# A change to a kernel

A Trainium2 kernel in raw Bass. Each change is traced through the code before it is run; then its result is given, and at the end why.

## The inputs

From the reference program:

~~~python
kernel_name = 'mk_metaformer_d1_conv_nchw768_r4_93a065'
~~~

The reference program's inputs, by name, type and shape:

~~~text
x: float32 [8, 192, 16, 16]
L0_conv_Wq: float32 [192, 192]
L0_conv_Wk: float32 [192, 192]
L0_conv_Wv: float32 [192, 192]
L0_conv_Wb: float32 [192, 12]
L0_conv_Wo: float32 [192, 192]
L0_ffn_gate_w: float32 [8, 192]
L0_ffn_gate_b: float32 [8]
L0_ffn_w_fc: float32 [8, 768, 192]
L0_ffn_b_fc: float32 [8, 768]
L0_ffn_w_proj: float32 [8, 192, 768]
L0_ffn_b_proj: float32 [8, 192]
~~~

## The kernel

This version passes the check below. Parts that the changes do not touch are left out, as marked.

~~~python
from contextlib import ExitStack
import concourse.bass as bass
from concourse import mybir
B, C, L = 8, 192, 256
TP = 128
NT = B * L // TP
H, D, CH = 12, 16, 16
NC = L // CH
HC = C // 2
KVW = 2 * H * D
QBW = H * D + H
E, HID = 8, 768
# ... lines 13 to 27 left out
CW = HM0 + C // 3
# ... lines 29 to 31 left out
INVERSE = {4: (0, 4), 5: (4, 8), 6: (8, 12), 7: (12, 15)}
LH = H // HS
ONE = 1
WSCALE = 64.0
GSCALE = 1024.0
SPILL = 2 * TP
def program(nc, x, consts, wqkvb, wo, gate, wfc, bias, wproj, out):
# ... lines 39 to 42 left out
    with ctx:
        def sb(name, shape, dt=f32):
            return ctx.enter_context(nc.sbuf_tensor(name, shape, dt))
        semaphores = []
        early = ctx.enter_context(ExitStack())
        held_by = [ctx]
        def sem(name):
            semaphores.append(held_by[0].enter_context(nc.semaphore(name)))
            return semaphores[-1]
        s_cst = sem("s_cst")
# ... lines 53 to 62 left out
        cst = sb("cst", [128, CW])
        ident = cst[:, ID0:ID0 + 128]
        x_sb = sb("x_sb", [128, NT, C])
# ... lines 66 to 100 left out
        def sbb(name, shape, dt=f32):
            return bridge.enter_context(nc.sbuf_tensor(name, shape, dt))
# ... lines 103 to 118 left out
        def load_lanes(eng, lanes, q, done):
            for g in range(HS):
                eng.dma_start(lanes[LP * g:LP * g + LP, :, :, :].rearrange("p i h j -> p i (h j)"),
                              d_n[8 * q:8 * q + 8, :, :].rearrange("t (c i) w -> (t c) i w", i=CH)
                              [:, :, g * LH * CH:(g + 1) * LH * CH]).then_inc(done, 16)
        lanes_in = [half[:, first:last, :].rearrange("p e n -> p (e n)")[:, 0:2 * LH * CH * CH].bitcast(f32)
                    .rearrange("p (i h j) -> p i h j", i=CH, h=LH)
                    for half, first, last in ((pjh, 0, 3), (pjl, E - 3, E))]
        inverses = [lanes_in[1], last_m]
        def load_inverse(eng, c):
            at = c % (NT // QT) * B
            for g in range(HS):
                eng.dma_start(mtc[c % DEEP][:, g * LH:(g + 1) * LH, :].rearrange("p h j -> p (h j)"),
                              inverses[c // (NT // QT)][LP * g + at:LP * g + at + B, :, :, :]
                              .rearrange("p i h j -> p i (h j)")).then_inc(ld_m[c % DEEP], 16)
        def load_kv(eng, c):
            eng.dma_start(kvt[c % DEEP][:, :, :].rearrange("p h d -> p (h d)"), d_kv[c, :, :]).then_inc(ld_kv[c % DEEP], 16)
        def load_q(eng, c):
            eng.dma_start(qt[c % DEEP][:, :, :].rearrange("p h d -> p (h d)"), d_q[c, :, :]).then_inc(ld_q[c % DEEP], 16)
        def load_p(eng, c):
            eng.dma_start(pt[c % DEEP][:, :, :].rearrange("p h i -> p (h i)"), d_pt[c, :, :]).then_inc(ld_p[c % DEEP], 16)
        def eliminate(eng, math, lane_n, lane_m, m, done, first):
            rows, w = CH - 1 - m, m + 1
            pr = prod[:, 0:rows * LH * w].rearrange("p (i h j) -> p i h j", i=rows, h=LH)
            below = lane_m[:, 0:w, :, m + 1:CH].rearrange("p j h i -> p i h j")
            if first + 2 * m > ONE:
                eng.wait_ge(done, first + 2 * m)
            math.tensor_tensor(
                pr, lane_n[:, m + 1:CH, :, m].unsqueeze(3).broadcast_to([128, rows, LH, w]),
                lane_m[:, 0:w, :, m].rearrange("p j h -> p h j").unsqueeze(1).broadcast_to([128, rows, LH, w]),
                ALU.mult).then_inc(done, 1)
            eng.wait_ge(done, first + 2 * m + 1)
            math.tensor_tensor(below, below, pr, ALU.subtract).then_inc(done, 1)
        held_by[0] = early
        PARTS = ((0, 4), (4, NT))
        s_x, s_w, s_wo = sem2("s_x"), sem("s_w"), sem("s_wo")
        s_bn, s_mv, s_sq, s_rs = sem("s_bn"), sem("s_mv"), sem("s_sq"), sem("s_rs")
        s_dv = sem("s_dv")
        s_eps = sem("s_eps")
        started = [0]
        def start_at_one(eng, end=None):
            end = len(semaphores) if end is None else end
            for s in semaphores[started[0]:end]:
                eng.sem_inc(s, ONE)
            started[0] = end
        def by_constant(eng, *values):
            for value in values:
                if not isinstance(value, int):
                    eng.compute_val(ONE + value)
            eng.wait_ge(s_cst, ONE + 16)
        def norm_statistics(chain, eps_done, lo, hi):
            me, mo = st_sb[:, lo:hi, 1], st_sb[:, lo:hi, 4]
            mn, ta, tb = mean[:, lo:hi], tmpa[:, lo:hi], tmpb[:, lo:hi]
            chain(nc.vector.tensor_tensor(mn, me, mo, ALU.add))
            chain(nc.vector.tensor_scalar(mn, mn, 0.5, None, ALU.mult))
            chain(nc.vector.tensor_tensor(ta, me, mn, ALU.subtract))
            chain(nc.vector.tensor_tensor(ta, ta, ta, ALU.mult))
            chain(nc.vector.tensor_tensor(tb, st_sb[:, lo:hi, 2], st_sb[:, lo:hi, 5], ALU.add))
            nc.vector.scalar_tensor_tensor(ta, tb, 1.0 / C, ta, ALU.mult, ALU.add).then_inc(eps_done, 1)
        with ExitStack() as mix:
            def sbm(name, shape, dt=f32):
                return mix.enter_context(nc.sbuf_tensor(name, shape, dt))
            tw = [sbm(f"tw{u}", [128, 2, C]) for u in range(2)]
            tTh = [sbm(f"tTh{u}", [HC, 2, 2, TP], f16) for u in range(2)]
            tTl = [sbm(f"tTl{u}", [HC, 2, 2, TP], f16) for u in range(2)]
            wqkvb_sb = sbm("wqkvb_sb", [HC, 2, KVW + QBW])
            wqh = sbm("wqh", [HC, 2, KVW + QBW], f16)
            wql = sbm("wql", [HC, 2, KVW + QBW], f16)
            kvw = [sbm(f"kvw{u}", [128, 2, H, 2 * D]) for u in range(2)]
            qw = [sbm(f"qw{u}", [128, 2, H, D]) for u in range(2)]
            qn = [sbm(f"qn{u}", [128, 2, H, 2 * D]) for u in range(2)]
            sqw = [sbm(f"sqw{u}", [128, 2, 2 * H, D]) for u in range(2)]
            ssw = [sbm(f"ssw{u}", [128, 2, 2 * H]) for u in range(2)]
            rnw = [sbm(f"rnw{u}", [128, 2, 2 * H]) for u in range(2)]
            kqT = [sbm(f"kqT{u}", [128, 3, 2, TP]) for u in range(2)]
            early_s = sbm("early_s", [1, 4])
            gm = sbm("gm", [128, 3, 4, 2 * CH])
            lane_n, lane_m = lanes_in
            t_ready, t_added, tT_filled, tT_out = sem("t_ready"), sem("t_added"), sem("tT_filled"), sem("tT_out")
            tT_high, wq_high, wq_low = sem("tT_high"), sem("wq_high"), sem("wq_low")
            kv_done, qb_done, kv_out, qb_out = sem("kv_done"), sem("qb_done"), sem("kv_out"), sem("qb_out")
            sn_done = sem("sn_done")
            sq_done, ss_done, bt_done, rn_done, qn_in = (sem("sq_done"), sem("ss_done"), sem("bt_done"),
                                                         sem("rn_done"), sem("qn_in"))
            kn_done = sem("kn_done")
            kT_filled, qT_filled, kT_out, qT_out = (sem("kT_filled"), sem("qT_filled"), sem("kT_out"),
                                                    sem("qT_out"))
            g_done, g_out, nb_in, n_ready = sem2("g_done"), sem("g_out"), sem("nb_in"), sem2("n_ready")
            st_kv, st_n, st_pt, st_q = sem2("st_kv"), sem2("st_n"), sem2("st_pt"), sem2("st_q")
            pads = sem("pads")
            def first_use(b):
                return isinstance(b, int) and b < 2
            def tT_bank(b):
                return 1 if isinstance(b, int) and b == 1 else 0
            def batch_steps(eng, step, before_last_two=None):
                with eng.Fori(0, B // 2 - 1) as r:
                    step(2 * r, 0, r, 2)
                    step(2 * r + 1, 1, r, 2)
                if before_last_two:
                    before_last_two()
                step(B - 2, 0, B // 2 - 1, 1)
                step(B - 1, 1, B // 2 - 1, 0)
            s_inv = sem("s_inv")
            ln_ld = sem("ln_ld")
# ... lines 223 to 229 stand in the diff
                        if part == 0:
# ... lines 231 to 236 stand in the diff
                        sp.dma_start(d_kv[ds(2 * b, 2), :, :].rearrange("t p c -> p t c"),
                                     kvw[u][:, :, :, :].rearrange("p t h d -> p t (h d)")).then_inc(st_kv[u], 16)
                        sp.dma_start(d_q[ds(2 * b, 2), :, :].rearrange("t p c -> p t c"),
                                     qw[u][:, :, :, :].rearrange("p t h d -> p t (h d)")).then_inc(st_q[u], 16)
                    def step(b, u, n, ahead):
                        for j in range(2):
                            if j and ahead:
                                store_kvq(b + 1, 1 - u, n + u)
                            by_constant(sp, b + 1)
                            sp.wait_ge(n_ready[j], ONE + b + 1)
                            sp.dma_start(d_n[ds(2 * b + j, 1), :, :].rearrange("t p c -> (t p) c"),
                                         nw[j][:, :, :, :].rearrange("p a r i -> p (a r i)")).then_inc(st_n[j] if b + 1 < B else end_n, 16)
                            sp.dma_start(d_pt[ds(2 * b + j, 1), :, :].rearrange("t p c -> (t p) c"),
                                         ptw[j][:, :, :, :].rearrange("p a r i -> p (a r i)")).then_inc(st_pt[j] if b + 1 < B else end_p, 16)
                    store_kvq(0, 0, 0)
                    for b in range(B):
                        if b + 1 == B:
                            sp.wait_ge(s_inv, ONE + 2 * (CH - 1))
                            for c in range(DEEP):
                                load_inverse(sp, c)
                        step(b, b % 2, b // 2, 2 if b + 2 < B else 1 if b + 1 < B else 0)
                        if b == 3:
                            for j in range(2):
                                sp.wait_ge(st_n[j], ONE + 16 * (b + 1))
                            load_lanes(sp, lane_n, 0, ln_ld)
                        if b == 5:
                            for c in range(DEEP):
                                load_kv(sp, c)
                                load_q(sp, c)
                                load_p(sp, c)
                    sp.wait_ge(s_wo, ONE + 16)
                    for u in range(2):
                        sp.wait_ge(st_kv[u], ONE + 16 * (B // 2))
                        sp.wait_ge(st_pt[u], ONE + 16 * (B - 1))
                        sp.wait_ge(st_n[u], ONE + 16 * (B - 1))
                        sp.wait_ge(st_q[u], ONE + 16 * (B // 2))
                @block.gpsimd
                def _(pool):
# ... lines 275 to 284 left out
                            nc.gpsimd.memset(lanes[:, j, :, j], 1.0).then_inc(pads, 1)
                    def residual(b, u):
                        pool.wait_ge(t_ready, ONE + b + 1)
                        nc.gpsimd.tensor_tensor(r_sb[:, ds(2 * b, 2), :], x_sb[:, ds(2 * b, 2), :],
                                                tw[u][:, :, :], ALU.add).then_inc(t_added, 1)
                    def squares(b, u):
                        pool.wait_ge(kv_out, ONE + 2 * b + 2)
                        pool.wait_ge(qb_out, ONE + 2 * b + 2)
                        pool.wait_ge(ss_done, ONE + b)
                        nc.gpsimd.tensor_tensor(sqw[u][:, :, 0:H, :], kvw[u][:, :, :, 0:D],
                                                kvw[u][:, :, :, 0:D], ALU.mult).then_inc(sq_done, 1)
                        nc.gpsimd.tensor_tensor(sqw[u][:, :, H:2 * H, :], qw[u][:, :, :, :],
                                                qw[u][:, :, :, :], ALU.mult).then_inc(sq_done, 1)
                    def step(b, u, n, ahead):
                        if ahead:
                            squares(b + 1, 1 - u)
                        if ahead == 2:
                            residual(b + 2, u)
                    def inverse(b):
                        lo, hi = INVERSE[b]
                        if lo == 0:
                            pool.wait_ge(pads, ONE + 2 + CH + 1)
                            pool.wait_ge(ln_ld, ONE + 16 * HS)
                        for m in range(lo, hi):
                            eliminate(pool, nc.gpsimd, lane_n, lane_m, m, s_inv, ONE)
                    residual(0, 0)
                    residual(1, 1)
                    squares(0, 0)
                    for q in range(QT):
                        unit_lanes(q)
                    with pool.Fori(0, B // 4) as r:
                        step(2 * r, 0, r, 2)
                        step(2 * r + 1, 1, r, 2)
                    for b in range(B // 2, B):
                        step(b, b % 2, b // 2, 2 if b + 2 < B else 1 if b + 1 < B else 0)
                        inverse(b)
                @block.scalar
                def _(act):
                    act.wait_ge(s_eps, ONE + 2)
                    def deviation(part):
                        lo, hi = PARTS[part]
                        act.wait_ge(s_mv, ONE + part + 1)
                        nc.scalar.activation(rstd[:, lo:hi], tmpa[:, lo:hi], ACT.Sqrt, bias=eps_c[:, 0:1])\
# ... lines 328 to 335 stand in the diff
                        act.wait_ge(tT_filled, ONE + b + 1)
                        if not first_use(b):
                            act.wait_ge(qb_done, ONE + 2 * b - 2)
                        nc.scalar.activation(tTh[u][:, :, :, :].rearrange("p a b n -> p (a b n)"),
                                             ps[0:HC, tT_bank(b), :], ACT.Copy).then_inc(tT_high, 1)
                    def out_kvq(b, u, n, parts=(0, 1)):
                        for j in parts:
                            act.wait_ge(kv_done, ONE + 2 * b + j + 1)
                            if j == 0 and b is not u:
                                act.wait_ge(st_kv[u], ONE + 16 * n)
                                act.wait_ge(kT_filled, ONE + 2 * b - 2)
                            nc.scalar.activation(kvw[u][:, j, :, :].rearrange("p h d -> p (h d)"),
                                                 ps[:, 2, 0:KVW], ACT.Silu, scale=1.0 / WSCALE).then_inc(kv_out, 1)
                            act.wait_ge(qb_done, ONE + 2 * b + j + 1)
                            if j == 0 and b is not u:
                                act.wait_ge(kn_done, ONE + b - 1)
                                act.wait_ge(st_q[u], ONE + 16 * n)
                            nc.scalar.activation(qw[u][:, j, :, :].rearrange("p h d -> p (h d)"),
                                                 ps[:, 3, 0:C], ACT.Silu, scale=1.0 / WSCALE)
                            nc.scalar.activation(beta[:, ds(2 * b + j, 1), :].rearrange("p t h -> p (t h)"),
                                                 ps[:, 3, C:QBW], ACT.Tanh, scale=0.5 / WSCALE).then_inc(qb_out, 1)
                    def lengths(b, u):
                        act.wait_ge(ss_done, ONE + b + 1)
                        if not first_use(b):
                            act.wait_ge(rn_done, ONE + b - 1)
                        nc.scalar.activation(rnw[u][:, :, :], ssw[u][:, :, :], ACT.Sqrt, bias=eps_c[:, 0:1])\
                            .then_inc(sn_done, 1)
                    def step(b, u, n, ahead):
                        for j in range(2):
                            act.wait_ge(g_done[j], ONE + b)
                            for k, (filled, taken) in enumerate(((kT_filled, kT_out), (qT_filled, qT_out))):
                                act.wait_ge(filled, ONE + 2 * b + j + 1)
                                nc.scalar.activation(kqT[j][:, :, k, :],
                                                     ps[:, 1 - k, 0:3 * TP].rearrange("p (a n) -> p a n", a=3),
                                                     ACT.Copy).then_inc(taken, 1)
                        if ahead:
                            lengths(b + 1, 1 - u)
                        if ahead == 2:
                            out_tT(b + 2, u)
                            nc.scalar.activation(early_s[:, 2:3], eps_c[0:1, 0:1], ACT.Silu)
                            out_kvq(b + 2, u, n + 1)
                    out_tT(0, 0)
                    out_tT(1, 1)
                    out_kvq(0, 0, 0)
                    out_kvq(1, 1, 0, (0,))
                    lengths(0, 0)
                    deviation(1)
                    nc.scalar.activation(early_s[:, 3:4], eps_c[0:1, 0:1], ACT.Silu)
                    out_kvq(1, 1, 0, (1,))
                    batch_steps(act, step)
                @block.vector
                def _(dve):
                    count = [0]
                    def chain(ins):
                        count[0] += 1
                        ins.then_inc(s_dv, 1)
                        dve.wait_ge(s_dv, ONE + count[0])
                    def moments(part):
                        lo, hi = PARTS[part]
                        dve.wait_ge(s_x[part], ONE + 16)
                        for t in range(lo, hi):
                            last = nc.vector.bn_stats(st_sb[:, t, :], x_sb[:, t, :])
                        last.then_inc(s_bn, 1)
                        dve.wait_ge(s_bn, ONE + part + 1)
                        norm_statistics(chain, s_mv, lo, hi)
                    def inverse_deviation(part):
                        lo, hi = PARTS[part]
                        dve.wait_ge(s_sq, ONE + part + 1)
# ... lines 404 to 411 stand in the diff
                        if not first_use(b):
                            dve.wait_ge(tT_filled, ONE + b - 1)
                            dve.wait_ge(t_added, ONE + b - 1)
                        for j in range(2):
                            last = nc.vector.tensor_scalar(tw[u][:, j, :],
                                                           x_sb[:, ds(2 * b + j, 1), :].rearrange("p t c -> p (t c)"),
                                                           mean[:, ds(2 * b + j, 1)], rstd[:, ds(2 * b + j, 1)],
                                                           ALU.subtract, ALU.mult)
                        last.then_inc(t_ready, 1)
                    def low_t(b, u):
                        dve.wait_ge(tT_high, ONE + b + 1)
                        if not first_use(b):
                            dve.wait_ge(qb_done, ONE + 2 * b - 2)
                        nc.vector.tensor_tensor(tTl[u][:, :, :, :].rearrange("p a b n -> p (a b n)"),
                                                ps[0:HC, tT_bank(b), :],
                                                tTh[u][:, :, :, :].rearrange("p a b n -> p (a b n)"), ALU.subtract)\
                            .then_inc(tT_out, 1)
                    def sums(b, u):
                        dve.wait_ge(sq_done, ONE + 2 * b + 2)
                        nc.vector.tensor_reduce(ssw[u][:, :, :], sqw[u][:, :, :, :], AX.X, ALU.add).then_inc(ss_done, 1)
                        nc.vector.tensor_scalar(beta[:, ds(2 * b, 2), :], beta[:, ds(2 * b, 2), :], 0.5, 0.5,
                                                ALU.mult, ALU.add).then_inc(bt_done, 1)
                    def norm(b, u):
                        dve.wait_ge(sn_done, ONE + b + 1)
                        nc.vector.reciprocal(rnw[u][:, :, :], rnw[u][:, :, :]).then_inc(rn_done, 1)
                        dve.wait_ge(rn_done, ONE + b + 1)
                        nc.vector.tensor_tensor(kvw[u][:, :, :, 0:D], kvw[u][:, :, :, 0:D],
                                                rnw[u][:, :, 0:H].unsqueeze(3).broadcast_to([128, 2, H, D]), ALU.mult)
                        nc.vector.tensor_tensor(qw[u][:, :, :, :], qw[u][:, :, :, :],
                                                rnw[u][:, :, H:2 * H].unsqueeze(3).broadcast_to([128, 2, H, D]), ALU.mult)\
                            .then_inc(qn_in, 1)
                        dve.wait_ge(qn_in, ONE + b + 1)
                        if not first_use(b):
                            dve.wait_ge(qT_filled, ONE + 2 * b - 2)
                        nc.vector.tensor_copy(qn[u][:, :, :, 0:D], qw[u][:, :, :, :]).then_inc(kn_done, 1)
                    def scores_out(b, j):
                        scores = ps[:, 4:8, 0:3 * 64].rearrange("p r (a s i) -> p a r s i", a=3, s=2)
                        dve.wait_ge(g_done[j], ONE + b + 1)
                        dve.wait_ge(st_pt[j], ONE + 16 * b)
                        dve.wait_ge(st_n[j], ONE + 16 * b)
                        nc.vector.tensor_tensor(
                            ptw[j][:, :, :, :], scores[:, :, :, 1, :],
                            cst[:, MU0:MU0 + 32].unsqueeze(1).unsqueeze(1).broadcast_to([128, 3, 4, 32]), ALU.mult)
                        nc.vector.tensor_tensor(
                            gm[:, :, :, :], scores[:, :, :, 0, :],
                            cst[:, MS0:MS0 + 32].unsqueeze(1).unsqueeze(1).broadcast_to([128, 3, 4, 32]), ALU.mult)\
                            .then_inc(g_out, 1)
                        dve.wait_ge(g_out, ONE + 2 * b + j + 1)
                        nc.vector.tensor_tensor(nw[j][:, :, :, :], gm[:, :, :, 0:CH], gm[:, :, :, CH:2 * CH], ALU.add)\
                            .then_inc(nb_in, 1)
                        dve.wait_ge(nb_in, ONE + 2 * b + j + 1)
                        nc.vector.tensor_tensor(
                            nw[j][:, :, :, :].rearrange("p a r i -> p (a r) i"),
                            nw[j][:, :, :, :].rearrange("p a r i -> p (a r) i"),
                            beta[:, ds(2 * b + j, 1), :].rearrange("p t h -> p (t h)").unsqueeze(2)
                            .broadcast_to([128, H, CH]), ALU.mult).then_inc(n_ready[j], 1)
                    def step(b, u, n, ahead):
                        if ahead == 2:
                            tokens(b + 2, u)
                        if ahead:
                            sums(b + 1, 1 - u)
                        dve.wait_ge(bt_done, ONE + b + 1)
                        scores_out(b, 0)
                        if ahead == 2:
                            low_t(b + 2, u)
                        if ahead:
                            norm(b + 1, 1 - u)
# ... lines 479 to 484 stand in the diff
                    sums(0, 0)
                    dve.wait_ge(pads, ONE + 2)
                    norm(0, 0)
                    inverse_deviation(1)
                    for b in range(B):
                        step(b, b % 2, b // 2, 2 if b + 2 < B else 1 if b + 1 < B else 0)
                @block.tensor
                def _(pe):
                    pe.wait_ge(s_cst, ONE + 16)
                    def token_transposes(b, u):
                        pe.wait_ge(t_ready, ONE + b + 1)
                        if not first_use(b):
                            pe.wait_ge(tT_out, ONE + b)
                            pe.wait_ge(qT_out, ONE + 2 * b - 2)
                        for j in range(2):
                            for hf in range(2):
                                q = 2 * j + hf
                                last = nc.tensor.transpose(ps[0:HC, tT_bank(b), q * TP:(q + 1) * TP],
                                                           tw[u][:, j, hf * HC:(hf + 1) * HC], ident)
                        last.then_inc(tT_filled, 1)
                    def products(bank, j, u, first, width):
                        k = 0
                        for hf in range(2):
                            for ts, ws in ((tTh, wqh), (tTl, wqh), (tTh, wql)):
                                last = nc.tensor.matmul(ps[:, bank, 0:width], ts[u][:, j, hf, :],
                                                        ws[:, hf, first:first + width], start=(k == 0), stop=(k == 5))
                                k += 1
                        return last
                    def project(b, u):
                        pe.wait_ge(tT_out, ONE + b + 1)
                        for j in range(2):
                            pe.wait_ge(kv_out, ONE + 2 * b + j)
                            products(2, j, u, 0, KVW).then_inc(kv_done, 1)
                            pe.wait_ge(qb_out, ONE + 2 * b + j)
                            products(3, j, u, KVW, QBW).then_inc(qb_done, 1)
                    def step(b, u, n, ahead):
                        pe.wait_ge(kn_done, ONE + b + 1)
                        for j in range(2):
                            for k, (src, filled, taken) in enumerate(((kvw[u], kT_filled, kT_out),
                                                                      (qn[u], qT_filled, qT_out))):
                                pe.wait_ge(taken, ONE + 2 * b + j)
                                if j == 0 and k == 1:
# ... lines 527 to 551 left out
                    pe.wait_ge(wq_low, ONE + 1)
# ... lines 553 to 555 left out
        with nc.Block() as block:
            @block.sync
            def _(sp):
                numbers = sorted(s.num for s in semaphores[1:])
# ... lines 560 to 576 left out
        with ExitStack() as scan:
            def sbs(name, shape, dt=f32):
                return scan.enter_context(nc.sbuf_tensor(name, shape, dt))
            def of(name):
                return ctx.enter_context(nc.semaphore(name))
# ... lines 582 to 594 left out
            fcs = [x_sb[:, :, :].rearrange("p t c -> p (t c)"), sbs("fcs1", [128, 3 * HID])]
# ... lines 596 to 608 left out
            def expert_in(eng, e):
                w = e % 2
                landed = fs_first if e == 1 else fs_ld[w]
                if e >= 2:
                    eng.wait_ge(fs_hi, 4 * (e - 1))
                    eng.wait_ge(fs_lo, 3 * (e - 1))
                eng.dma_start(fcs[w][:, 0:HID], wfc[e, 0:128, :]).then_inc(landed, 16)
                eng.dma_start(fcs[w][0:64, HID:2 * HID], wfc[e, 128:C, :]).then_inc(landed, 16)
                eng.dma_start(fcs[w][64:128, HID:2 * HID], wfc[e, 0:64, :]).then_inc(landed, 16)
                eng.dma_start(fcs[w][:, 2 * HID:3 * HID], wfc[e, 64:C, :]).then_inc(landed, 16)
                eng.dma_start(pjs[w][:, :], wproj[e, :, :]).then_inc(landed, 16)
            with nc.Block() as block:
# ... lines 621 to 652 left out
                def _(pool):
                    def spread(dst, src, done):
                        for a in range(2):
                            last = nc.gpsimd.tensor_scalar(
                                dst[:, :, a, :].rearrange("p g (h d) -> p g h d", d=D),
                                src.rearrange("p (g h) d -> p g h d", g=HG), cst[:, MP0 + a:MP0 + a + 1], None, ALU.mult)
                        last.then_inc(done, 1)
                    nc.gpsimd.memset(zero[:, :], 0.0).then_inc(zu, 1)
                    for c in range(NC):
# ... lines 662 to 666 left out
                        if c == 0:
                            expert_in(pool, 0)
                            pool.wait_ge(wo_h, 1)
                            nc.gpsimd.tensor_tensor(wol[:, :, :], wo_sb[:, :, :], woh[:, :, :], ALU.subtract)\
# ... lines 671 to 683 left out
                    chain(nc.gpsimd.tensor_tensor(gtl[:, :, :], gts[:, :, :], gth[:, :, :], ALU.subtract))
                    chain(nc.gpsimd.memset(ones[:, :], 1.0))
                    chain(nc.gpsimd.tensor_copy(tri[:, :], cst[:, TR0:TR0 + TP]))
                    chain(nc.gpsimd.tensor_copy(count16[:, :], cst[:, IO0:IO0 + TP]))
                    chain(nc.gpsimd.tensor_copy(row16[:, :], cst[:, DI0:DI0 + NT]))
                    chain(nc.gpsimd.tensor_scalar(bq[:, :], bq[:, :], WSCALE / 8, 8.0, ALU.mult, ALU.mult))
                    chain(nc.gpsimd.tensor_copy(bqh[:, :], bq[:, :]))
                    chain(nc.gpsimd.tensor_tensor(bql[:, :], bq[:, :], bqh[:, :], ALU.subtract))
# ... lines 692 to 695 left out
                def _(dve):
                    def spread_m(c):
# ... lines 698 to 705 left out
                        nc.vector.tensor_tensor(
                            mb[u][:, :, :, :], mtc[v][:, :, :].unsqueeze(2).broadcast_to([128, H, 2, CH]),
                            cst[:, MP0:MP0 + 2].unsqueeze(1).unsqueeze(3).broadcast_to([128, H, 2, CH]), ALU.mult)\
                            .then_inc(mb_done, 1)
                    def expert_low(i):
# ... lines 711 to 714 left out
                        if i % 2 == 0:
                            dve.wait_ge(fs_hi, 4 * e + 2)
                            nc.vector.scalar_tensor_tensor(w_up[3][:, e, :], fcs[w][:, 0:HID], WSCALE, w_up[0][:, e, :],
                                                           ALU.mult, ALU.subtract).then_inc(fs_lo, 1)
                        else:
                            dve.wait_ge(fs_hi, 4 * e + 4)
                            nc.vector.scalar_tensor_tensor(w_up[4][0:64, e, :], fcs[w][0:64, HID:2 * HID], WSCALE,
                                                           w_up[1][0:64, e, :], ALU.mult, ALU.subtract).then_inc(fs_lo, 1)
                            nc.vector.scalar_tensor_tensor(pjl[:, e, :], pjs[w][:, :], WSCALE, pjh[:, e, :],
                                                           ALU.mult, ALU.subtract).then_inc(fs_lo, 1)
                    def o_low(c):
# ... lines 726 to 728 left out
                        nc.vector.tensor_tensor(oTl[c % 2][:, :, :].rearrange("p a n -> p (a n)"), ps[0:HC, 7, 0:2 * TP],
                                                oTh[c % 2][:, :, :].rearrange("p a n -> p (a n)"), ALU.subtract)\
                            .then_inc(ol_done, 1)
                    def y_in(c):
                        dve.wait_ge(y_done, c + 1)
                        nc.vector.scalar_tensor_tensor(r_sb[:, c, :], ps[:, 7, 2 * TP:2 * TP + C], 1.0 / WSCALE, r_sb[:, c, :],
# ... lines 735 to 740 left out
                    for c in range(NC):
# ... lines 742 to 746 left out
                        nc.vector.tensor_tensor(uo[u][:, :], ub[u][:, :, :].rearrange("p h d -> p (h d)"), ps[:, 5, 0:C],
                                                ALU.subtract).then_inc(u_done, 1)
# ... lines 749 to 752 left out
                        if c + 1 < NC:
# ... lines 754 to 756 left out
                            nc.vector.tensor_tensor(
                                s_sb[1 - u][:, :, :, :], state.rearrange("p b (g n) -> p b g n", n=GW),
                                cst[:, HM0:HM0 + GW].unsqueeze(1).unsqueeze(1).broadcast_to([128, 4, HG, GW]), ALU.mult)\
# ... lines 760 to 780 left out
                def _(act):
                    def w_in(c):
# ... lines 783 to 787 left out
                        for a in range(2):
                            last = nc.scalar.activation(wx[u][:, :, a, :].rearrange("p g (h d) -> p g h d", d=D),
                                                        both[:, 0, :, :, :], ACT.Copy, scale=cst[:, MP0 + a:MP0 + a + 1])
# ... lines 791 to 793 left out
                        nc.scalar.activation(ub[u][:, :, :].rearrange("p (g h) d -> p g h d", g=HG), both[:, 1, :, :, :],
                                             ACT.Copy).then_inc(ub_done, 1)
                    def spread_q(c):
# ... lines 797 to 800 left out
                        for a in range(2):
                            last = nc.scalar.activation(qx[u][:, :, a, :].rearrange("p g (h d) -> p g h d", d=D),
                                                        qt[v][:, :, :].rearrange("p (g h) d -> p g h d", g=HG), ACT.Copy,
                                                        scale=cst[:, MP0 + a:MP0 + a + 1])
                        last.then_inc(qx_done, 1)
                    def w_turned(c):
# ... lines 807 to 809 left out
                        nc.scalar.activation(wT[c % 2][:, :, :].rearrange("p g n -> p (g n)"), ps[:, 6, 0:HG * TP], ACT.Copy)\
                            .then_inc(w_out, 1)
                    def q_turned(c):
# ... lines 813 to 815 left out
                        nc.scalar.activation(qT[c % 2][:, :, :].rearrange("p g n -> p (g n)"), ps[:, 6, 0:HG * TP], ACT.Copy)\
                            .then_inc(q_out, 1)
                    def o_high(c):
# ... lines 819 to 821 left out
                        nc.scalar.activation(oTh[c % 2][:, :, :].rearrange("p a n -> p (a n)"), ps[0:HC, 7, 0:2 * TP],
                                             ACT.Copy).then_inc(oh_done, 1)
                    def o_in(c):
# ... lines 825 to 827 left out
                        nc.scalar.activation(ow[c % 2][:, :], ps[:, 5, C:2 * C], ACT.Copy).then_inc(ow_done, 1)
                    def expert_high(i):
                        e, w = i // 2, i // 2 % 2
                        if i % 2 == 0:
# ... lines 832 to 835 left out
                            for k in range(2):
                                nc.scalar.activation(w_up[k][:, e, :], fcs[w][:, k * HID:(k + 1) * HID], ACT.Copy,
                                                     scale=WSCALE).then_inc(fs_hi, 1)
                        else:
                            nc.scalar.activation(w_up[2][:, e, :], fcs[w][:, 2 * HID:3 * HID], ACT.Copy, scale=WSCALE)\
                                .then_inc(fs_hi, 1)
                            nc.scalar.activation(pjh[:, e, :], pjs[w][:, :], ACT.Copy, scale=WSCALE).then_inc(fs_hi, 1)
                    nc.scalar.activation(woh[:, :, :], wo_sb[:, :, :], ACT.Copy, scale=WSCALE)
                    nc.scalar.activation(wo_sb[:, :, :], wo_sb[:, :, :], ACT.Copy, scale=WSCALE).then_inc(wo_h, 1)
# ... lines 845 to 868 left out
                def _(pe):
                    def first(c):
                        return isinstance(c, int) and c == 0
                    def by_constant(*values):
# ... lines 873 to 875 left out
                        pe.wait_ge(s_cst, ONE + 16)
# ... lines 877 to 1002 left out
        in_tile = [x_sb[:, :, :].rearrange("p t c -> p (t c)")[:, k * NT * TP // 2:(k + 1) * NT * TP // 2].bitcast(f16)
                   .rearrange("p (t i) -> p t i", t=NT) for k in range(2)]
        route = ctx.enter_context(ExitStack())
        def sbr(name, shape, dt=f32):
            return route.enter_context(nc.sbuf_tensor(name, shape, dt))
# ... lines 1008 to 1010 left out
        met = sbr("met", [128, ST])
# ... lines 1012 to 1021 left out
        key = sbr("key", [128, NT, E])
# ... lines 1023 to 1029 left out
        before = sbr("before", [128, 2, E, E])
# ... lines 1031 to 1042 left out
        def route_sync(sp):
            for k, part in enumerate((bqh, bql)):
                sp.dma_start(d_b[k:k + 1, 0:E * HID].rearrange("a (q n) -> (a q) n", q=64), part[:, 0:E * HID // 64])\
                    .then_inc(s_bp, 16)
                sp.dma_start(d_b[k:k + 1, E * HID:E * (HID + C)].rearrange("a (q n) -> (a q) n", q=64),
                             part[:, E * HID // 64:E * (HID + C) // 64]).then_inc(s_bp, 16)
# ... lines 1049 to 1059 left out
        def route_vector(dve):
            def normed(r):
                for u in range(4):
# ... lines 1063 to 1065 left out
                    nc.vector.tensor_scalar(xw[u][:, :],
                                            r_sb[:, ds(t, 1), :].rearrange("p t c -> p (t c)"),
                                            mean[:, ds(t, 1)], rstd[:, ds(t, 1)], ALU.subtract, ALU.mult)\
                        .then_inc(xw_done[u], 1)
            def low_halves(r):
                for u in range(4):
                    dve.wait_ge(xh_done[u], ONE + r + 1)
                    nc.vector.tensor_tensor(xl[u][0:HC, :, :],
                                            ps[0:HC, u, 0:2 * TP].rearrange("p (h n) -> p h n", h=2),
                                            xh[u][0:HC, :, :], ALU.subtract).then_inc(xl_done[u], 1)
# ... lines 1076 to 1095 left out
            first = cst[:, TB0:TB0 + E].unsqueeze(1).broadcast_to([128, NT, E])
            for k in range(2):
                chain(nc.vector.tensor_reduce(top[k][:, :], sc[:, :, :], AX.X, ALU.max))
                chain(nc.vector.tensor_tensor(key[:, :, :], sc[:, :, :], wide(top[k][:, :]), ALU.is_equal))
                chain(nc.vector.tensor_tensor(key[:, :, :], key[:, :, :], first, ALU.mult))
                chain(nc.vector.tensor_reduce(kmax[:, :], key[:, :, :], AX.X, ALU.max))
                chain(nc.vector.tensor_tensor(sel[k], key[:, :, :], wide(kmax[:, :]), ALU.is_equal))
# ... lines 1103 to 1106 left out
            nc.vector.tensor_tensor(gates[:, 1, :], top[1][:, :], top[0][:, :], ALU.subtract).then_inc(ex_in, 1)
            dve.wait_ge(rk_done, ONE + 1)
            chain(nc.vector.tensor_copy(load[:, :], ps[:, 5, 0:E]))
            chain(nc.vector.tensor_tensor(more[:, :, :], load[:, :].unsqueeze(2).broadcast_to([128, E, NX]),
                                          cst[:, TS0:TS0 + NX].unsqueeze(1).broadcast_to([128, E, NX]), ALU.is_gt))
# ... lines 1112 to 1118 left out
            chain(nc.vector.tensor_tensor(before[:, :, :, :], items[:, :, :].unsqueeze(2).broadcast_to([128, 2, E, E]),
                                          cst[:, EB0:EB0 + E * E].rearrange("p (a b) -> p a b", a=E).unsqueeze(1)
# ... lines 1121 to 1131 left out
            chain(nc.vector.scalar_tensor_tensor(shift[:, :], lone[:, :], float(TP), ends[:, :], ALU.mult, ALU.subtract))
# ... lines 1133 to 1153 left out
            unit = cst[:, US0:US0 + 1]
# ... lines 1155 to 1157 left out
            chain(nc.vector.tensor_tensor(owned[0][:, :], owned[0][:, :], owned[1][:, :], ALU.subtract))
            chain(nc.vector.tensor_tensor(owned[0][:, :], owned[0][:, :], owned[2][:, :], ALU.add))
            chain(nc.vector.tensor_tensor(owned[0][:, :], owned[0][:, :], cst[:, IO0:IO0 + E], ALU.mult))
# ... lines 1161 to 1168 left out
            nc.vector.tensor_scalar(take[:, :], met[:, :], 1.0, 0.0, ALU.subtract, ALU.max).then_inc(take_in, 1)
            chain(nc.vector.scalar_tensor_tensor(free[:, :], met[:, :], 0.0, cst[:, DM0:DM0 + ST],
                                                 ALU.is_equal, ALU.mult))
            nc.vector.scalar_tensor_tensor(give[:, :], met[:, :], 1.0, free[:, :], ALU.subtract, ALU.add).then_inc(give_in, 1)
        def route_gpsimd(pool):
# ... lines 1174 to 1177 left out
            with pool.Fori(0, B // 2) as r:
                for u in range(4):
                    by_constant(pool, r + 1)
                    pool.wait_ge(r16_high[u], ONE + r + 1)
                    nc.gpsimd.tensor_tensor(x16[u][:, C:2 * C], xw[u][:, :], x16[u][:, 0:C], ALU.subtract)\
                        .then_inc(r16_done[u], 1)
        def route_scalar(act):
            with act.Fori(0, B // 2) as r:
                for u in range(4):
                    act.wait_ge(xw_done[u], ONE + r + 1)
                    act.wait_ge(st_x[u], ONE + 16 * r)
                    nc.scalar.activation(x16[u][:, 0:C], xw[u][:, :], ACT.Copy).then_inc(r16_high[u], 1)
                for u in range(4):
# ... lines 1191 to 1193 left out
                    nc.scalar.activation(xh[u][0:HC, :, :],
                                         ps[0:HC, u, 0:2 * TP].rearrange("p (h n) -> p h n", h=2), ACT.Copy)\
# ... lines 1196 to 1252 left out
        with nc.Block() as block:
# ... lines 1254 to 1257 left out
            def _(pe):
# ... lines 1259 to 1269 left out
                def up(s, e):
# ... lines 1271 to 1275 left out
                    w = [t[0:66 if k == 4 else 128, ds(e, 1), :].rearrange("p e n -> p (e n)") for k, t in enumerate(w_up)]
# ... lines 1277 to 1284 left out
                def down(s, e):
# ... lines 1286 to 1293 left out
                    for m in range(HB):
                        if m % 2 == 0:
                            pe.wait_ge(hl_done, ONE + NP * s + m // 2 + 1)
                        for k, (hs, ws) in enumerate(((hh, ph), (hl, ph), (hh, pl))):
# ... lines 1298 to 1330 left out
            def _(act):
                def bias_rows(s):
                    act.wait_ge(xs_in, ONE + s + 1)
                    nc.scalar.activation(xb[s % 2][0:64, 0:width(s)], xs[s % 2][0:64, width(s):2 * width(s)], ACT.Copy).then_inc(xb_in, 1)
# ... lines 1335 to 1338 left out
                for s in range(SL):
                    u = s % 2
                    for i in range(NP):
# ... lines 1342 to 1344 left out
                        nc.scalar.activation(hw[u][:, i, 0:2 * width(s)], ps[:, NP * u + i, 0:2 * width(s)], ACT.Gelu_apprx_tanh,
                                             scale=1.0 / WSCALE).then_inc(hw_done, 1)
# ... lines 1347 to 1349 left out
            def _(dve):
# ... lines 1351 to 1358 left out
                nc.vector.scalar_tensor_tensor(g_low[:, :, :], gates[:, :, :], GSCALE, g_high[:, :, :],
                                               ALU.mult, ALU.subtract).then_inc(g_cols, 1)
                dve.wait_ge(g_cols, ONE + 2)
                for k in range(2):
                    for at, g in enumerate((g_high, g_low)):
# ... lines 1364 to 1367 left out
                nc.vector.tensor_scalar(by_slot[:, :, :], ps[:, 6, 0:2 * ST].rearrange("p (a i) -> p a i", a=2),
                                        1.0 / (GSCALE * WSCALE), None, ALU.mult).then_inc(g_cols, 1)
# ... lines 1370 to 1374 left out
                for s in range(SL):
                    u, n = s % 2, 2 * width(s)
                    for i in range(NP):
# ... lines 1378 to 1382 left out
                        nc.vector.tensor_tensor(hl[u][:, i, 0:n], hw[u][:, i, 0:n], hh[u][:, i, 0:n], ALU.subtract)\
# ... lines 1384 to 1389 left out
                    for half, at in enumerate(units(s)):
# ... lines 1391 to 1393 left out
            def _(pool):
                def gather(s):
                    for half, at in enumerate(units(s)):
# ... lines 1397 to 1405 left out
                for s in range(SL):
# ... lines 1407 to 1414 left out
                    for half, at in enumerate(units(s)):
# ... lines 1416 to 1443 left out
def kernel(**inputs):
# ... lines 1445 to 1447 left out
    a = {k: np.asarray(v) for k, v in inputs.items()}
# ... lines 1449 to 1457 left out
    wqkvb = np.concatenate([kv, a["L0_conv_Wq"], a["L0_conv_Wb"]], axis=1)
    tokens = a["x"].reshape(B, C, NC, CH).transpose(2, 0, 3, 1).reshape(NT, TP, C)
    fc, pj = a["L0_ffn_w_fc"], a["L0_ffn_w_proj"]
    arrays = {
        "x": tokens.transpose(1, 0, 2).reshape(TP, NT * C),
        "consts": constants(),
        "wqkvb": halves(wqkvb),
# ... lines 1465 to 1474 left out
    args.append(nc.dram_tensor("out", (TP * NT + SPILL, C), f32, kind="ExternalOutput").ap())
# ... lines 1476 to 1479 left out
~~~

## The check

Each version is built for the chip and then run in the instruction-level simulator with its race detector on. The run must end, and the outputs must be finite and agree with the reference within bounds. A version can fail by a data race, a semaphore race, a deadlock, NaN or inf, wrong values, a read of memory that it has not written, or a refusal by the build. The simulator fills memory that was never written with NaN and refuses most reads of bytes that still belong to an earlier tile.

## Change 1, to the kernel above

~~~diff
--- before.py
+++ after.py
@@ -223,7 +223,6 @@
             with nc.Block() as block:
                 @block.sync
                 def _(sp):
-                    start_at_one(sp)
                     for part, (lo, hi) in enumerate(PARTS):
                         sp.dma_start(x_sb[:, lo:hi, :], x.rearrange("p (t c) -> p t c", t=NT)[:, lo:hi, :])\
                             .then_inc(s_x[part], 16)
@@ -231,6 +230,7 @@
                             sp.dma_start(wqkvb_sb[:, :, :], wqkvb.rearrange("p (a n) -> p a n", a=2)).then_inc(s_w, 16)
                             sp.dma_start(cst[:, :], consts).then_inc(s_cst, 16)
                     sp.dma_start(wo_sb[:, :, :], wo.rearrange("p (a n) -> p a n", a=2)).then_inc(s_wo, 16)
+                    start_at_one(sp)
                     def store_kvq(b, u, n):
                         by_constant(sp, b + 1, n + 1)
                         sp.wait_ge(kn_done, ONE + b + 1)
@@ -328,8 +328,7 @@
                             .then_inc(s_sq, 1)
                     nc.scalar.activation(early_s[:, 0:1], eps_c[0:1, 0:1], ACT.Sqrt)
                     act.wait_ge(s_w, ONE + 16)
-                    nc.scalar.activation(wqh[:, :, :], wqkvb_sb[:, :, :], ACT.Copy, scale=WSCALE)
-                    nc.scalar.activation(wqkvb_sb[:, :, :], wqkvb_sb[:, :, :], ACT.Copy, scale=WSCALE).then_inc(wq_high, 1)
+                    nc.scalar.activation(wqh[:, :, :], wqkvb_sb[:, :, :], ACT.Copy, scale=WSCALE).then_inc(wq_high, 1)
                     deviation(0)
                     nc.scalar.activation(early_s[:, 1:2], eps_c[0:1, 0:1], ACT.Silu)
                     def out_tT(b, u):
@@ -404,8 +403,6 @@
                         nc.vector.reciprocal(rstd[:, lo:hi], rstd[:, lo:hi]).then_inc(s_rs, 1)
                         dve.wait_ge(s_rs, ONE + part + 1)
                     moments(0)
-                    dve.wait_ge(wq_high, ONE + 1)
-                    nc.vector.tensor_tensor(wql[:, :, :], wqkvb_sb[:, :, :], wqh[:, :, :], ALU.subtract).then_inc(wq_low, 1)
                     inverse_deviation(0)
                     dve.wait_ge(s_cst, ONE + 16)
                     def tokens(b, u):
@@ -479,6 +476,9 @@
                         scores_out(b, 1)
                     tokens(0, 0)
                     tokens(1, 1)
+                    dve.wait_ge(wq_high, ONE + 1)
+                    nc.vector.scalar_tensor_tensor(wql[:, :, :], wqkvb_sb[:, :, :], WSCALE, wqh[:, :, :],
+                                                   ALU.mult, ALU.subtract).then_inc(wq_low, 1)
                     low_t(0, 0)
                     low_t(1, 1)
                     moments(1)
~~~

### Trace

1. Hunks in order.
 - Sync: `start_at_one(sp)` moves from before the five input DMAs to after them. It touches every semaphore created since `started[0]`.
 - Scalar: the in-place scaling of `wqkvb_sb` goes, and `wq_high` is now raised by the write of `wqh`.
 - Vector: the early `wql` subtraction and its `wq_high` wait go from between `moments(0)` and `inverse_deviation(0)`.
 - Vector: a `scalar_tensor_tensor` forming `wql` from `wqkvb_sb`, `WSCALE` and `wqh` is added after `tokens(1, 1)`, with the `wq_high` wait.

2. Scalar hunk: does anything still need a scaled `wqkvb_sb`? The only printed reader is the `wql` instruction, which now multiplies by `WSCALE` itself: 64·w − f16(64·w), as before. Multiplying by 64 is exact apart from overflow. `wq_high` counts one increment plus ONE, so `wait_ge(wq_high, ONE + 1)` still asks for 2.

3. New vector instruction: are operands and order sound? `wqkvb_sb`, `wqh` and `wql` are SBUF tensors [96, 2, 588], all starting alike, so the Trainium skill's warning about two inputs in different quadrants does not apply. The weight DMA is ordered by `act.wait_ge(s_w, ONE + 16)` before the write of `wqh`, whose increment vector awaits. The same operation form makes `w_up[3]`.

4. Does moving `wql` make a cycle? Scalar raises `wq_high` before `deviation(0)`, after only `s_eps` and `s_w`. Vector reaches `wql` after `tokens`, which needs `s_mv`, `s_sq`, `s_rs` and `s_cst`. Tensor waits `wq_low` at 2; `wql` waits for nothing from tensor. No cycle. The later `low_t(0, 0)` waits for `tT_high` as before.

5. Sync hunk, DMA semaphores: `s_x[0]` gets +16 from the DMA and +1 from `sem_inc`, in either order. `dve.wait_ge(s_x[0], ONE + 16)` asks for 17, the whole total, so both are needed. The same holds for `s_w`, `s_cst` and `s_wo`. No value is lost, and sync waits for nothing before the increments, so no hang follows.

6. Sync hunk, the other semaphores: what ordered the starting +1 before? It preceded the DMA issue in sync's program, so anyone past `s_x` or `s_cst` at 17 knew that every starting +1 had been made. Now the DMAs are issued first, and their completion says nothing about increments further down the list.

7. Take `t_ready`. Its first contributors are the sync +1, `tokens(0, 0)` +1 and `tokens(1, 1)` +1. `token_transposes(0, 0)` has `pe.wait_ge(t_ready, ONE + b + 1)`, which asks for 2. Can that be met without the sync +1? Vector executes `tokens(0, 0)` and `tokens(1, 1)` with no wait on a consumer, since `first_use(b)` skips both waits. So 2 can be sync + first tokens, or first + second tokens.

8. Is the sync +1 ordered earlier by another wait? Before `tokens`, vector waits on `s_x`, `s_bn`, `s_dv`, `s_sq`, `s_rs` and `s_cst`. Each proves its own starting +1 and those before it in sync's order, and the one on `s_sq`, whose increment scalar makes after its wait on `s_eps`, also those up to `s_eps`. The creation order is `s_x … s_rs, s_dv, s_eps`, then `t_ready`. `start_at_one` walks this list upward, so `t_ready` comes after all of them. `wq_high` lies later in the list, but vector waits on it only after both `tokens`. Nothing printed closes the gap.

9. A possible second place, `pads`: vector has `dve.wait_ge(pads, ONE + 2)`. Gpsimd's latest printed proof is `pool.wait_ge(ss_done, ONE + b)`, and `ss_done` precedes `pads` in the list. `unit_lanes` then raises `pads`; if no left-out gpsimd line waits for `pads` first, 3 can come from three gpsimd increments or two plus sync's.

10. Are data endangered? A missing +1 only makes a count smaller, so each wait becomes stricter. Producers on one engine add in order, hence the bytes awaited are written. Values stay right; what breaks is the unique set of increments that meets a wait.

11. A middle trip, `tokens(2)`: `tT_filled` waits at `ONE + b - 1` = 2 come later and add no earlier order. The last trips lie after sync has finished.

12. Weighing: the weight hunks close. The moved increments leave `t_ready` at 2 reachable by different increments, the first such wait met, with `pads` next. The forecast is a report of a semaphore race. The doubt is whether the detector judges by the run's actual timing, where sync probably adds its ones long before the data land.

Verdict before the run: it fails with a semaphore race (chance of passing: 30 in 100).

### Result

The version failed with a semaphore race.

~~~text
SemaphoreRace: PE (I-968) waits for semaphore $123 t_ready >= 2, which can be met by SP (I-68) (incremented it to 1), DVE (I-646) (incremented it to 2) and also by DVE (I-646) (incremented it to 2), DVE (I-648) (incremented it to 3): on hardware the wait may pass after either.
~~~

## Trying a fix

Steps 6 to 8 found it: PE's `t_ready >= 2` accepts SP (I-68) with DVE (I-646), or DVE (I-646) with DVE (I-648). `start_at_one(sp)` can precede the `cst` DMA, whose `s_cst` vector awaits before `tokens`; step 9's `pads` is then ordered too, if it was not before.

~~~diff
--- before.py
+++ after.py
@@ -229,7 +229,7 @@
                         if part == 0:
                             sp.dma_start(wqkvb_sb[:, :, :], wqkvb.rearrange("p (a n) -> p a n", a=2)).then_inc(s_w, 16)
+                            start_at_one(sp)
                             sp.dma_start(cst[:, :], consts).then_inc(s_cst, 16)
                     sp.dma_start(wo_sb[:, :, :], wo.rearrange("p (a n) -> p a n", a=2)).then_inc(s_wo, 16)
-                    start_at_one(sp)
                     def store_kvq(b, u, n):
                         by_constant(sp, b + 1, n + 1)
~~~

The first `x` and weight DMAs still go ahead of the increments. Reaching 17 on `s_cst` now proves every starting increment before either `tokens` call, so `t_ready` at 2 has one set. `s_x[0]` and `s_w` still need their whole 17. The earlier waits on `s_bn`, `s_mv` and `s_sq` are followed by their second producers only after the wait. The left-out opening of gpsimd is the remaining risk. Chance of passing: 85 in 100.

The patched version passed the check.

The run confirms the order: 17 on `s_cst` now follows every starting increment of this call, so the patch cures the fault. It gives up part of the move: the loads of `cst`, the second part of `x` and `wo` again follow the increments. The weight hunks passed along with it and were not run alone. The forecast's risk in gpsimd rests on left-out lines. The patched version was not run on a chip.

## Why change 1 failed

The rule, from the message, is that one wait must not be meetable by different increments. The old kernel kept it by making the +1s before issuing the DMAs, so a completed input DMA proved them all.

By the code's arithmetic a chip keeps its data at this wait: a late +1 only delays PE, and either pair contains the increment of `tokens(0, 0)`. Only the checker objects; not run on a chip.

The trace in hindsight. Steps 6 to 8 decided it, with both of the message's pairs of increments.

Step 11 is false: "The last trips lie after sync has finished"; sync still stores for `b` up to 7, and only its starting increments are over. Step 12's "with `pads` next" is likely false: vector's `pads` wait follows `low_t(0, 0)`, so scalar's wait for `tT_filled` at 2 comes earlier, and SP's +1 there is equally unproven (whether a second transpose can stand in rests on left-out PE lines).

Step 9 rests partly on left-out gpsimd lines. The patched version has no such `pads` fault: vector is past `s_cst` at 17, and so, through `t_ready` in `residual(0, 0)`, is gpsimd before `unit_lanes`.

Step 12's doubt is settled: the checker flagged an alternative although its own run had SP's increment first.

To carry over. When semaphore starting increments are moved past the DMA issues, check for each wait that counts a starting increment whether an uncounted one could stand in for it. An uncounted increment is safe when it is ordered after the wait, or after the increments that the wait counted, the starting one among them. A wait needing a semaphore's whole total proves that semaphore's own +1 and those earlier in the same engine's list. It proves later ones only where another increment that it needs is ordered after them, as the completion of the `cst` DMA is in the patch.
